# A change to a kernel

A Trainium2 kernel in Tile for eight cores. Each change is traced through the code before it is run; then its result is given, and at the end why.

## The inputs

From the reference program:

~~~python
kernel_name = 'mk_decoder_postln_d1_seqx_r8_4bc967'
~~~

The reference program's inputs, by name, type and shape, before any split over the cores:

~~~text
x: bfloat16 [32, 64, 512]
ctx_4096: bfloat16 [32, 64, 512]
L0_xattn_Wq: bfloat16 [512, 64]
L0_xattn_Wk: bfloat16 [512, 64]
L0_xattn_Wv: bfloat16 [512, 64]
L0_xattn_Wo: bfloat16 [64, 512]
L0_xattn_bo: bfloat16 [64]
L0_xattn_g: bfloat16 [1, 64, 1]
L0_ffn_w_gate: bfloat16 [1376, 512]
L0_ffn_w_up: bfloat16 [1376, 512]
L0_ffn_w_down: bfloat16 [512, 1376]
~~~

## The kernel

This version passes the check below. Parts that the changes do not touch are left out, as marked.

~~~python
# ... lines 1 to 5 stand in the diff
I16 = mybir.dt.int16
A = mybir.AluOpType
F = mybir.ActivationFunctionType
X = mybir.AxisListType
EIGHT = ("core_a", "core_b", "hbm")
GROUPS = [list(range(8))]
FFN, HID, NG = 1376, 512, 43
LIMIT = 128 * (32 + 2 * 512)
# ... lines 14 to 23 left out
class Plan:
    def __init__(self, banks, given=()):
        self.given, self.base = set(given), 0
        self.ops, self.last_w, self.readers, self.banks = [], {}, {}, banks
    def op(self, eng, dur, fn, r=(), w=(), lat=60, take=(), boost=0):
        i = len(self.ops)
        deps = set()
        for tok in r:
            if tok in self.last_w:
                deps.add(self.last_w[tok])
            else:
                assert tok in self.given, tok
        for tok in w:
            deps.update(self.readers.get(tok, ()))
            if tok in self.last_w:
                deps.add(self.last_w[tok])
        for tok in r:
            self.readers.setdefault(tok, []).append(i)
        for tok in w:
            self.last_w[tok] = i
            self.readers[tok] = []
        deps.discard(i)
        self.ops.append(dict(i=i, eng=eng, dur=dur, fn=fn, deps=deps, lat=lat, take=tuple(take), boost=boost + self.base, uses=set(r) | set(w)))
        return i
    def order(self):
        ops, n = self.ops, len(self.ops)
        succ = [[] for _ in ops]
        for o in ops:
            for d in o["deps"]:
                succ[d].append(o["i"])
        dist = [0.0] * n
        for i in reversed(range(n)):
            dist[i] = ops[i]["dur"] + ops[i]["lat"] + max((dist[k] for k in succ[i]), default=0.0)
        last_use = {}
        for o in ops:
            for tok in o["uses"]:
# ... lines 60 to 66 stand in the diff
        while ready_at:
            best = None
            for i, ra in ready_at.items():
                o = ops[i]
# ... lines 71 to 83 stand in the diff
            assert best is not None, "no bank is free"
            _, i, start = best
            o = ops[i]
            for k, ra in ready_at.items():
                p = ops[k]
                if p["eng"] == o["eng"] and not p["take"] and k != i:
                    st = max(ra, avail.get(p["eng"], 0.0))
# ... lines 91 to 104 stand in the diff
            done_at[i] = ends + o["lat"]
            for tok in o["uses"]:
# ... lines 107 to 113 stand in the diff
                if left[k] == 0:
                    ready_at[k] = max(done_at[d] for d in ops[k]["deps"])
        assert len(out) == n
        self.starts = {i: st for st, _, i in out}
        return [i for _, _, i in out]
    def emit(self):
        for i in self.order():
            self.ops[i]["fn"]()
class Direct:
    def op(self, eng, dur, fn, **kw):
        fn()
def dv(n, mode=1):
    return 70 + 1.042 * n / mode
def ac(n, aps=0):
    return 45 + 0.884 * n + 93 * aps
def kernel(tc, ins, outs):
    nc = tc.nc
# ... lines 131 to 137 stand in the diff
            if name not in tiles:
# ... lines 139 to 146 stand in the diff
        cx = T((128, 2, 512), BF, "cx")
        wqn = T((128, 4, 64), BF, "wqn")
        wkn = T((128, 4, 64), BF, "wkn")
        wvn = T((128, 4, 64), BF, "wvn")
        won = T((64, 512), BF, "won")
        bo2 = T((128, 1), BF, "bo2")
        g2 = T((128, 1), BF, "g2")
# ... lines 154 to 164 stand in the diff
        ld("xR", xR[:], x[:, :, :].rearrange("(s h) c l -> (h c) s l", h=2), lat=3500)
        wr = [ins["L0_ffn_w_gate"], ins["L0_ffn_w_up"]]
# ... lines 167 to 173 stand in the diff
        for i in range(2):
            ld("wgu%db" % i, wgu[0:48, i, 5], wr[i][640:688, :], lat=2500)
        ld("wvn", wvn[:], ins["L0_xattn_Wv"][:, :].rearrange("(j p) c -> p j c", p=128))
        ld("won", won[:], ins["L0_xattn_Wo"][:, :])
# ... lines 178 to 184 stand in the diff
        ident = T((128, 128), BF, "ident")
        ident2 = T((128, 128), BF, "ident2")
        bd = T((128, 16, 4, 32), BF, "bd")
        ones2 = T((128, 128), BF, "ones2")
# ... lines 189 to 193 left out
        negh = T((128, 1), F32, "negh")
        onef = T((128, 2), F32, "onef")
        wvo = T((65, 4, 2, 65), BF, "wvo")
        cT = T((128, 2, 4, 2, 65), BF, "cT")
# ... lines 198 to 204 stand in the diff
        P.op("POOL", 500, c_ident, w=["ident"], boost=90000)
        P.op("DVE", 100, lambda: v.tensor_scalar(out=ident2[:], in0=ident[:], scalar1=2.0, scalar2=None, op0=A.mult), r=["ident"], w=["ident2"])
        P.op("ACT", 1300, lambda: a.preload_act_table_set("natural_log_exp_and_others"), w=["table"], boost=80000)
        warm = T((128, 512), BF, "warm")
        P.op("DVE", 350, lambda: v.memset(warm[:].bitcast(F32), 0.0), w=["warm"], boost=90000)
        def c_warm():
            p_ = psum("pw")
            for _ in range(5):
                t.matmul(p_[:], warm[:, 0:128], warm[:], start=True, stop=True)
        P.op("PE", 2000, c_warm, r=["warm"], w=["pw"], take=["pw"], boost=90000)
        P.op("DVE", 1100, lambda: v.memset(bd[:].rearrange("p g l n -> p (g l n)").bitcast(F32), 0.0), w=["bd"], boost=80000)
        def c_small():
            g.memset(zb[:], 16 * 0.34657359027997264 + 2.0794415416798357)
            g.memset(epsb[:], 1e-5)
            g.memset(negh[:], -0.5)
# ... lines 220 to 222 left out
            for bh in range(2):
                for j in range(4):
                    for h2 in range(2):
                        c0 = 64 * (1 - bh)
                        g.memset(indd[64 * h2:64 * h2 + 64, bh, j, c0:c0 + 64].rearrange("p (r h) -> p r h", h=8)[:, :, 2 * j + h2], 1.0)
# ... lines 228 to 232 left out
        P.op("POOL", 2500, c_small, w=["small"], boost=30000)
        def c_zero():
            g.memset(WkT[64:128, 0, :], 0.0)
            g.memset(WkT[0:64, 1, :], 0.0)
        P.op("POOL", 1000, c_zero, w=["WkT0"], boost=60000)
        def c_zero2():
            g.memset(cT[:, :, :, :, 64:65], 1.0)
            g.memset(wvo[:], 0.0)
            g.memset(wvo[64:65, :, :, 64:65], 1.0)
        P.op("POOL", 700, c_zero2, w=["cT0", "wvo"], boost=30000)
        def c_zero3():
# ... lines 244 to 253 stand in the diff
        pe = T((128, 2, 32, 8), BF, "pe")
        pn = T((128, 2, 32, 8), BF, "pn")
        pt = T((128, 16, 32), BF, "pt")
        mx, sm = T((128, 16), F32, "mx"), T((128, 16), F32, "sm")
# ... lines 258 to 261 left out
        for hf in range(2):
            def s1_scores(hf=hf):
                psum("sc%d" % hf)
# ... lines 265 to 268 left out
            P.op("PE", 1050, s1_scores, r=["xT"], w=["sc%d" % hf], take=["sc%d" % hf], boost=B1)
        P.op("DVE", 1130, lambda: v.tensor_copy(out=xTl[:, 0:32, :], in_=xT[:, :, 0:32].rearrange("c b l -> c l b")), r=["xT"], w=["xTl0"], boost=B1 + 20000)
        P.op("POOL", 1130, lambda: g.tensor_copy(out=xTl[:, 32:64, :], in_=xT[:, :, 32:64].rearrange("c b l -> c l b")), r=["xT"], w=["xTl1"], boost=B1)
        def s1_xt():
            xtp = psum("xtp", (128, 16, 64), BF)
            for gi in range(16):
                t.transpose(xtp[:, gi, :], xTl[:, 4 * gi:4 * gi + 4, :].rearrange("c l b -> c (l b)"), ident[0:64, 0:64])
        P.op("PE", 900, s1_xt, r=["xTl0", "xTl1", "ident"], w=["xtp"], take=["xtp"], boost=B1 - 10000)
        P.op("ACT", 950, lambda: a.copy(out=XT[:], in_=bank["xtp"][:]), r=["xtp", "table"], w=["XT"], boost=50000)
        for hf in range(2):
            h_ = str(hf)
            gs_ = slice(8 * hf, 8 * hf + 8)
            P.op("DVE", dv(256), lambda hf=hf, gs_=gs_: v.tensor_reduce(out=mx[:, gs_], in_=scv(hf), axis=X.X, op=A.max), r=["sc" + h_], w=["mx" + h_], boost=B1)
            P.op("DVE", dv(256), lambda hf=hf, gs_=gs_: v.tensor_tensor(out=sd[:, gs_], in0=scv(hf), in1=mx[:, gs_].unsqueeze(2).to_broadcast([128, 8, 32]), op=A.subtract), r=["sc" + h_, "mx" + h_], w=["sd" + h_], boost=B1)
            P.op("ACT", ac(256), lambda hf=hf, gs_=gs_: a.activation(out=pe[:, hf].rearrange("p m g -> p g m"), in_=sd[:, gs_], func=F.Exp, scale=0.125), r=["sd" + h_, "table"], w=["pe" + h_], boost=B1)
            P.op("DVE", dv(256), lambda hf=hf, gs_=gs_: v.tensor_reduce(out=sm[:, gs_], in_=pe[:, hf].rearrange("p m g -> p g m"), axis=X.X, op=A.add), r=["pe" + h_], w=["sm" + h_], boost=B1)
# ... lines 285 to 288 left out
            P.op("DVE", dv(256, 2), lambda hf=hf, gs_=gs_: v.tensor_tensor(out=pn[:, hf], in0=pe[:, hf], in1=smb[:, gs_].unsqueeze(1).to_broadcast([128, 32, 8]), op=A.mult), r=["pe" + h_, "smb" + h_], w=["pn" + h_], boost=B1)
# ... lines 290 to 297 left out
                        (v if en == "DVE" else g).tensor_copy(out=o_, in_=i_)
                P.op(en, du, s1_bd, r=["pt" + h_, "bd"], w=["bd%d%d" % (hf, l4)], boost=B1)
        def c_zero5():
            g.memset(M[:].rearrange("p b j h o -> p (b j h o)").bitcast(F32), 0.0)
            g.memset(WqS[:].rearrange("p b q -> p (b q)").bitcast(F32), 0.0)
            for bh in range(2):
                for q in range(2):
                    r0 = 64 * (1 - bh) + 32 * q
                    ap = WqS[r0:r0 + 32, bh, :].rearrange("p (h d) -> p h d", d=64)
                    g.affine_select(out=ap, in_=ap, pattern=[[-1, 8], [0, 64]], compare_op=A.not_equal, fill=-1.0, base=0, channel_multiplier=1)
        M = T((128, 4, 4, 2, 64), BF, "M")
        P.op("POOL", 4000, c_zero5, r=["xTl1"], w=["M0", "WqS0"], boost=20000)
        ysend = T((128, 16, 64), BF, "ysend")
        for hf in range(2):
            def s1_x2(hf=hf):
                p_ = psum("mg%d" % hf)
                t.matmul(p_[:].rearrange("p (n l) -> p n l", n=16), ident2[:], xR[:, :, 32 * hf:32 * hf + 32], start=True, stop=False, skip_group_check=True)
            P.op("PE", 250, s1_x2, r=["ident2", "xR"], w=["mg%d" % hf], take=["mg%d" % hf], boost=B1)
            def s1_msg(hf=hf):
                mgv = bank["mg%d" % hf][:].rearrange("p (n g l) -> p g n l", n=16, g=8)
                for gg in range(8):
                    for bh in range(2):
                        rhs = bd[:, 8 * hf + gg].rearrange("p l (n h) -> p h n l", h=2)[:, bh]
                        t.matmul(mgv[64 * bh:64 * bh + 64, gg], XT[:, 8 * hf + gg, :], rhs, start=False, stop=True, skip_group_check=True)
            P.op("PE", 650, s1_msg, r=["XT", "bd%d0" % hf, "bd%d1" % hf, "bd%d2" % hf, "bd%d3" % hf, "mg%d" % hf], w=["mgx%d" % hf], boost=B1)
            for q, en in enumerate(("ACT", "DVE")):
                def s1_y(hf=hf, q=q):
                    o_ = ysend[:, 8 * q:8 * q + 8, 32 * hf:32 * hf + 32]
                    i_ = bank["mg%d" % hf][:].rearrange("p (n l) -> p n l", n=16)[:, 8 * q:8 * q + 8]
                    if q == 0:
                        a.copy(out=o_, in_=i_)
                    else:
                        v.tensor_copy(out=o_, in_=i_)
                P.op(en, 330, s1_y, r=["mgx%d" % hf, "mg%d" % hf], w=["y%d%d" % (hf, q)], boost=B1)
        yrec = T((128, 8, 2, 64), BF, "yrec")
        def exch(dst, src, stream, acq, **kw):
            with tc.collective(replica_groups=GROUPS, shared_outs=[acq], sems=1, stream=stream) as cc:
                (rs,) = cc.sems
                inc = cc.remote_dma_broadcast_einops(dst, src, remote_sem=rs, **kw)
# ... lines 337 to 349 stand in the diff
                    if eng == "ACT":
# ... lines 351 to 359 stand in the diff
                g.tensor_copy(out=WqS[sl, h, :], in_=WqT[sl, h, :])
        P.op("POOL", 1000, c_wqs, r=["Twqn", "WqS0"], w=["WqS"])
        WoT = T((128, 4, 64), BF, "WoT")
        def c_wo():
            p_ = psum("pwo", (128, 1024), BF)
            for j in range(4):
                t.transpose(p_[:, 64 * j:64 * j + 64], won[:, 128 * j:128 * j + 128], ident[0:64, 0:64])
        P.op("PE", 250, c_wo, r=["won", "ident"], w=["pwo"], take=["pwo"])
        P.op("DVE", 200, lambda: v.tensor_scalar(out=WoT[:].rearrange("p j o -> p (j o)"), in0=bank["pwo"][:, 0:256], scalar1=0.125, scalar2=None, op0=A.mult), r=["pwo"], w=["WoT"])
        def c_wvo():
            for h2 in range(2):
                p_ = psum("pv%d" % h2)
                for j in range(4):
                    t.matmul(p_[0:64, 64 * j:64 * j + 64], wvn[64 * h2:64 * h2 + 64, j, :], WoT[64 * h2:64 * h2 + 64, j, :], start=True, stop=True)
        P.op("PE", 500, c_wvo, r=["wvn", "WoT"], w=["pv0", "pv1"], take=["pv0", "pv1"])
        for h2 in range(2):
            P.op("DVE", 340, lambda h2=h2: v.tensor_copy(out=wvo[0:64, :, h2, 0:64], in_=bank["pv%d" % h2][0:64, 0:256].rearrange("p (j o) -> p j o", j=4)), r=["pv%d" % h2, "wvo"], w=["wvo%d" % h2])
        rkall = T((128, 4, 4), F32, "rkall")
        def k_m(P, b):
            pr, bh = b // 2, b % 2
            gs = T((65, 512), BF, "gs%d" % b)
            P.op("DVE", dv(512), lambda: v.tensor_copy(out=gs[:], in_=bank["gt%d%d" % (pr, bh)][0:65, :]), r=["gt%d%d" % (pr, bh)], w=["gs%d" % b])
            def mm():
                mp = psum("mp%d" % b, (128, 4, 65))
                for j in range(4):
                    for h2 in range(2):
                        t.matmul(mp[64 * h2:64 * h2 + 64, j, :], gs[:, 128 * j + 64 * h2:128 * j + 64 * h2 + 64], wvo[:, j, h2, :], start=True, stop=True)
            P.op("PE", 350, mm, r=["gs%d" % b, "wvo0", "wvo1"], w=["mp%d" % b], take=["mp%d" % b])
# ... lines 388 to 393 stand in the diff
                    t.transpose(p_[:, 128 * nt:128 * nt + 128], cx[:, pr, 128 * nt:128 * nt + 128], ident[:])
            P.op("PE", 300, c_ct, r=["cx", "ident"], w=["pct%d" % pr], take=["pct%d" % pr])
            P.op("DVE", 350, lambda pr=pr: v.tensor_copy(out=cT[:, pr, :, :, 0:64], in_=bank["pct%d" % pr][:, 0:512].rearrange("p (n h c) -> p n h c", n=4, h=2)), r=["pct%d" % pr, "cT0"], w=["cT%d" % pr])
            for nt in range(4):
                for bh in range(2):
                    k_ = "%d%d%d" % (pr, nt, bh)
                    ke = T((128, 512), BF, "ke" + k_) if pr == 0 else None
                    if pr == 0:
                        bank["ke" + k_] = ke
                    kt = bank["ke0%d%d" % (nt, bh)]
                    def k_proj(pr=pr, nt=nt, bh=bh, k_=k_):
                        t.matmul(psum("kp" + k_)[:], cx[:, pr, 128 * nt:128 * nt + 128], WkT[:, bh, :], start=True, stop=True)
                    P.op("PE", 225, k_proj, r=["cx", "Twkn"], w=["kp" + k_], take=["kp" + k_])
                    P.op("ACT", ac(512), lambda k_=k_, kt=kt: a.activation(out=kt[:], in_=bank["kp" + k_][:], func=F.Exp), r=["kp" + k_, "table"], w=["ke%d%d" % (nt, bh)])
                    def k_g(pr=pr, nt=nt, bh=bh, kt=kt):
                        if nt == 0:
                            psum("gt%d%d" % (pr, bh))
                        t.matmul(bank["gt%d%d" % (pr, bh)][0:65, :], cT[:, pr, nt, bh, :], kt[:], start=(nt == 0), stop=(nt == 3))
                    gt = "gt%d%d" % (pr, bh)
# ... lines 413 to 428 stand in the diff
        BW = 15000
        for i in range(2):
            nm = "w%d" % i
            wv_ = wgu[:, i].rearrange("p r (q j) -> p (r q) j", j=32)
            am = T((128, 24), BF, "am" + nm)
            P.op("DVE", dv(768), lambda am=am, wv_=wv_: v.tensor_reduce(out=am[:], in_=wv_, axis=X.X, op=A.max, apply_absolute_value=True), r=["wgu%da" % i, "wgu%db" % i], w=["am" + nm], boost=BW)
            pw, iv = scales(P, nm, am, 24, BW)
            zw = T((128, 768), BF, "z" + nm)
            zv = zw[:].rearrange("p (q j) -> p q j", j=32)
            P.op("POOL", 1500, lambda zv=zv, wv_=wv_, iv=iv: g.tensor_tensor(out=zv, in0=wv_, in1=bcj(iv[:], 24), op=A.mult), r=["iv" + nm], w=["z" + nm], boost=BW)
            rounding(P, "z" + nm, zw[:], 768, BW)
            P.op("POOL", 1500, lambda zv=zv, pw=pw: g.tensor_tensor(out=zv, in0=zv, in1=bcj(pw[:], 24), op=A.mult), r=["pw" + nm], w=["z" + nm], boost=BW)
            def w_t(zw=zw, i=i):
                p_ = psum("pwt%d" % i, (128, 1024), BF)
                for r_ in range(6):
                    rows = 128 if r_ < 5 else 48
                    t.transpose(p_[:, 128 * r_:128 * r_ + rows], zw[0:rows, 128 * r_:128 * r_ + 128], ident[0:rows, 0:rows])
            P.op("PE", 400, w_t, r=["z" + nm, "ident"], w=["pwt%d" % i], take=["pwt%d" % i], boost=BW)
            P.op("DVE", 440, lambda i=i: v.tensor_copy(out=wsend[:, i], in_=bank["pwt%d" % i][:, 0:688]), r=["pwt%d" % i], w=["ws%d" % i], boost=BW)
        wg = T((128, 2, 8, 688), BF, "wg")
        P.op("POOL", 60, lambda: exch(wg[:], wsend[:], "wg", wg[:], repeat="R p t f -> S p t R f"), r=["ws0", "ws1"], w=["wg"], lat=9500, boost=BW)
        amd = T((128, 22), BF, "amd")
        P.op("DVE", dv(704), lambda: v.tensor_reduce(out=amd[:], in_=wd[:], axis=X.X, op=A.max, apply_absolute_value=True), r=["wd0", "wd1"], w=["amd"])
        pwd, ivd = scales(P, "d", amd, 22)
        zd = T((128, 22, 32), BF, "zd")
        P.op("POOL", 1450, lambda: g.tensor_tensor(out=zd[:], in0=wd[:], in1=bcj(ivd[:], 22), op=A.mult), r=["ivd"], w=["zd"])
        rounding(P, "zd", zd[:].rearrange("p q j -> p (q j)"), 704)
        P.op("DVE", dv(704), lambda: v.tensor_tensor(out=qd[:].rearrange("p j q -> p q j"), in0=zd[:], in1=bcj(pwd[:], 22), op=A.mult), r=["zd", "pwd"], w=["qd"])
# ... lines 457 to 473 left out
        wdn = T((128, 8, 11, 64), BF, "wdn")
        P.op("POOL", 60, lambda: exch(wdn[:].rearrange("p R c o -> p R (c o)"), dsend[:].rearrange("p c o -> p (c o)"), "wd", wdn[:], repeat="R p f -> S p R f"), r=["dsend"], w=["wdn"], lat=5500)
        bog, bof, gf = T((128, 1), F32, "bog"), T((128, 1), F32, "bof"), T((128, 1), F32, "gf")
# ... lines 477 to 481 left out
        def norm(P, nm, src, tok, dst, dtok, n_apply):
            st, ag, ln_ = T((128, 6), F32, "st" + nm), T((128, 2), F32, "ag" + nm), T((128, 1), F32, "ln" + nm)
# ... lines 484 to 488 left out
                P.op("DVE", n_apply, lambda o_=o_, i_=i_: v.tensor_scalar(out=o_, in0=i_, scalar1=ag[:, 0:1], scalar2=ln_[:], op0=A.subtract, op1=A.mult), r=[tok, "ln" + nm, "ag" + nm], w=[dtok])
        x1s, x2s, yos, oalls = [], [], [], []
        for pr in range(2):
# ... lines 492 to 495 left out
        def q_fast(P, pr):
            p_ = str(pr)
            yv = yrec[:, :, pr, :]
            x1f = x1s[pr]
            norm(P, "a" + p_, yv, "yrec", [(T((128, 8, 64), BF, "x1" + p_)[:], yv)], "x1" + p_, 330)
            R = T((128, 2, 512), BF, "R" + p_)
            def q_r():
                g.tensor_copy(out=R[0:64, 0], in_=x1f[0:64])
                g.tensor_copy(out=R[64:128, 1], in_=x1f[64:128])
            P.op("POOL", 1000, q_r, r=["x1" + p_], w=["Rx" + p_])
            Ed = [T((128, 512), BF, "Ed%d%d" % (pr, i)) for i in range(3)]
            En = [T((128, 512), BF, "En%d%d" % (pr, i)) for i in range(3)]
            lnd, lb = T((128, 512), F32, "lnd" + p_), T((128, 512), BF, "lb" + p_)
            for i in range(8):
                j, bh = i // 2, i % 2
                k_ = "%d%d" % (pr, i)
                e, et = Ed[i % 3], "Ed%d%d" % (pr, i % 3)
                P.op("PE", 265, lambda j=j, bh=bh, k_=k_: t.matmul(psum("qp" + k_)[:], WqT[:, bh, 128 * j:128 * j + 128], x1f, start=True, stop=True), r=["Twqn", "x1" + p_], w=["qp" + k_], take=["qp" + k_])
                P.op("ACT", ac(512), lambda e=e, k_=k_: a.activation(out=e[:], in_=bank["qp" + k_][:], func=F.Exp), r=["qp" + k_], w=[et])
                def q_d(i=i, j=j, bh=bh, e=e):
                    if i == 0:
                        psum("dn" + p_)
                    t.matmul(bank["dn" + p_][:], indd[:, bh, j], e[:], start=(i == 0), stop=(i == 7))
                P.op("PE", 265, q_d, r=[et, "small"] + (["dn" + p_] if i else []), w=["dn" + p_], take=[] if i else ["dn" + p_])
            P.op("ACT", ac(512), lambda: a.activation(out=lnd[:], in_=bank["dn" + p_][:], func=F.Ln), r=["dn" + p_], w=["lnd" + p_])
            P.op("DVE", dv(512, 2), lambda: v.tensor_copy(out=lb[:], in_=lnd[:]), r=["lnd" + p_], w=["lb" + p_])
            for bh in range(2):
                sl = slice(64 * (1 - bh), 64 * (1 - bh) + 64)
                P.op("DVE", dv(512), lambda sl=sl, bh=bh: v.scalar_tensor_tensor(out=R[sl, bh], in0=lb[sl], scalar=nmask[sl], in1=lnd[sl], op0=A.mult, op1=A.add), r=["lb" + p_, "lnd" + p_, "small"], w=["Rl%d%d" % (pr, bh)])
            fl = T((128, 512), BF, "fl" + p_)
            P.op("POOL", 1200, lambda: g.tensor_tensor(out=lnd[:], in0=lb[:], in1=lb[:], op=A.mult), r=["Rl%d0" % pr, "Rl%d1" % pr, "lb" + p_], w=["lnd" + p_], boost=-20000)
            P.op("POOL", 1850, lambda: g.tensor_scalar(out=fl[:], in0=lnd[:], scalar1=1560.0, scalar2=None, op0=A.is_le), r=["lnd" + p_], w=["fl" + p_], boost=-20000)
            for i in range(8):
                j, bh = i // 2, i % 2
                k_ = "%d%d" % (pr, i)
                e, et = En[i % 3], "En%d%d" % (pr, i % 3)
                P.op("PE", 265, lambda j=j, bh=bh, k_=k_: t.matmul(psum("qn" + k_)[:], WqS[:, bh, 128 * j:128 * j + 128], R[:, bh], start=True, stop=True), r=["WqS", "Rx" + p_, "Rl%d%d" % (pr, bh)], w=["qn" + k_], take=["qn" + k_])
                P.op("ACT", ac(512), lambda e=e, k_=k_: a.activation(out=e[:], in_=bank["qn" + k_][:], func=F.Exp), r=["qn" + k_], w=[et])
                def q_o(i=i, j=j, bh=bh, e=e):
                    if i == 0:
                        psum("ot" + p_)
                    t.matmul(bank["ot" + p_][:], M[:, 2 * pr + bh, j].rearrange("p h o -> p (h o)"), e[:], start=(i == 0), stop=(i == 7))
                P.op("PE", 265, q_o, r=[et, "M%d" % (2 * pr + bh)] + (["ot" + p_] if i else []), w=["ot" + p_], take=[] if i else ["ot" + p_])
        def k_safe(b):
            pr, bh = b // 2, b % 2
            et = T((128, 4, 512), BF, "et")
            for j in range(4):
                ks, pp = psum("ks"), psum("kst", (128, 1024), BF)
                nm, e = T((128, 1), F32, "nmx"), T((128, 512), BF, "esafe")
# ... lines 545 to 547 left out
                for nt in range(4):
                    t.transpose(pp[:, 128 * nt:128 * nt + 128], e[:, 128 * nt:128 * nt + 128], ident[:])
                v.tensor_copy(out=et[:, :, 128 * j:128 * j + 128], in_=pp[:, 0:512].rearrange("p (n q) -> p n q", n=4))
            gt = psum("gt%d%d" % (pr, bh))
            for nt in range(4):
                t.matmul(gt[0:65, :], cT[:, pr, nt, bh, :], et[:, nt, :], start=(nt == 0), stop=(nt == 3))
        def q_safe(pr):
            ot = psum("ot%d" % pr)
            ET = T((128, 4, 512), BF, "et")
            for bh in range(2):
                for nt in range(4):
                    qs, pp = psum("ks"), psum("kst", (128, 1024), BF)
                    m8, e, sd8 = T((128, 8), F32, "m8"), T((128, 512), BF, "esafe"), T((128, 512), F32, "sd8")
                    t.matmul(qs[:], x1s[pr][:, 128 * nt:128 * nt + 128], WqT[:, bh, :], start=True, stop=True)
                    h8 = lambda ap: ap.rearrange("p (h d) -> p h d", d=64)
                    v.tensor_reduce(out=m8[:], in_=h8(qs[:]), axis=X.X, op=A.max)
                    v.tensor_tensor(out=h8(sd8[:]), in0=h8(qs[:]), in1=m8[:].unsqueeze(2).to_broadcast([128, 8, 64]), op=A.subtract)
                    a.activation(out=sd8[:], in_=sd8[:], func=F.Exp)
                    v.tensor_reduce(out=m8[:], in_=h8(sd8[:]), axis=X.X, op=A.add)
                    v.reciprocal(out=m8[:], in_=m8[:])
                    v.tensor_tensor(out=h8(e[:]), in0=h8(sd8[:]), in1=m8[:].unsqueeze(2).to_broadcast([128, 8, 64]), op=A.mult)
                    for j in range(4):
                        t.transpose(pp[:, 128 * j:128 * j + 128], e[:, 128 * j:128 * j + 128], ident[:])
                    v.tensor_copy(out=ET[:, :, 128 * nt:128 * nt + 128], in_=pp[:, 0:512].rearrange("p (j n) -> p j n", j=4))
                for j in range(4):
                    t.matmul(ot[:], M[:, 2 * pr + bh, j].rearrange("p h o -> p (h o)"), ET[:, j, :], start=(bh == 0 and j == 0), stop=(bh == 1 and j == 3))
        def post(P, pr):
            p_ = str(pr)
            x1f, x2 = x1s[pr], x2s[pr]
# ... lines 577 to 583 stand in the diff
            P.op("ACT", ac(512, 1), lambda lns=lns, rr=rr: a.activation(out=rr[:], in_=lns[:], func=F.Exp, scale=-0.5, bias=zb[:]), r=["lns" + p_, "small"], w=["rr" + p_])
# ... lines 585 to 640 stand in the diff
                        pp = psum("pt" + nm, (128, 1024), BF)
# ... lines 642 to 673 stand in the diff
        def f_ok():
            rk_ = rkall[:].rearrange("p b j -> p (b j)")
            g.tensor_scalar(out=okf[:, 2:18], in0=rk_, scalar1=2.0 ** -57, scalar2=None, op0=A.is_ge)
            g.tensor_scalar(out=okf[:, 18:34], in0=rk_, scalar1=2.0 ** 57, scalar2=None, op0=A.is_le)
        P.op("POOL", 200, f_ok, r=["rk0", "rk1", "rk2", "rk3"], w=["okf"])
        for pr in range(2):
            def f_cnt(pr=pr):
                p_ = psum("cn%d" % pr)
                for k in range(4):
                    t.matmul(p_[:, 0:1], tiles["fl%d" % pr][:, 128 * k:128 * k + 128], onef[:, 1:2].bitcast(BF)[:, 0:1], start=(k == 0), stop=(k == 3))
            P.op("PE", 200, f_cnt, r=["fl%d" % pr, "small"], w=["cn%d" % pr], take=["cn%d" % pr])
            P.op("DVE", 70, lambda pr=pr: v.tensor_copy(out=okf[:, pr:pr + 1], in_=bank["cn%d" % pr][:, 0:1]), r=["cn%d" % pr], w=["ok%d" % pr])
        P.op("PE", 200, lambda: t.matmul(psum("ok")[0:1, 0:34], onef[:, 0:1], okf[:], start=True, stop=True), r=["okf", "ok0", "ok1", "small"], w=["ok"], take=["ok"])
        def f_sum():
# ... lines 688 to 696 stand in the diff
                k_m(D, b)
# ... lines 698 to 705 stand in the diff
        P2.emit()
~~~

## The check

Each version is built for the chip and then run in the instruction-level simulator with its race detector on. The run must end, and the outputs must be finite and agree with the reference within bounds. A version can fail by a data race, a semaphore race, a deadlock, NaN or inf, wrong values, a read of memory that it has not written, or a refusal by the build. The simulator fills memory that was never written with NaN and refuses most reads of bytes that still belong to an earlier tile. Tile gives a tile its slot at its first write; tiles of one tag take their slots in the order in which the code first writes them, while other ready work may be reordered; a deadlock over slots is found when the kernel is built. The race detector takes semaphore waits and drains, with what follows from them, as order. Queue order serves between TensorE's matmuls and transposes, except in the row-tile case below; on another engine it does not order a compute instruction's write after an earlier compute instruction's read, whatever the distance. It also counts as data races, when nothing orders them, two engines on one PSUM bank and 32-partition quadrant, reads included; two matmuls from different row tiles of one tiling mode into one bank and quadrant; and two Pool instructions in which different Q7 cores both read or both write the same 16 partitions, the cores being counted from each operand's start partition. A wait on an engine's compute instruction covers its earlier compute instructions. Most reads of SBUF or PSUM bytes last written under another tensor's name are refused, padding included.

## Change 1, to the kernel above

~~~diff
--- before.py
+++ after.py
@@ -1,5 +1,6 @@
 from concourse import mybir
 import concourse.bass as bass
+from concourse.dve_ops import TENSOR_MUL_SAT
 BF = mybir.dt.bfloat16
 F32 = mybir.dt.float32
 F32R = mybir.dt.float32r
@@ -60,7 +61,8 @@
                 last_use.setdefault(tok, []).append(o["i"])
         taken = {tok for o in ops for tok in o["take"]}
         pending = {tok: len(set(last_use[tok])) for tok in taken}
-        free, frees = self.banks, []
+        free = [(0.0, b) for b in range(self.banks)]
+        self.bank_of = {}
         avail, done_at, left = {}, {}, [len(o["deps"]) for o in ops]
         ready_at = {i: 0.0 for i in range(n) if left[i] == 0}
         out = []
@@ -71,13 +73,9 @@
                 start = max(ra, avail.get(o["eng"], 0.0))
                 need = len(o["take"])
                 if need:
-                    fr = sorted(frees)
-                    if free >= need:
-                        pass
-                    elif free + len(fr) >= need:
-                        start = max(start, fr[need - free - 1])
-                    else:
+                    if len(free) < need:
                         continue
+                    start = max(start, sorted(free)[need - 1][0])
                 key = (start, -(dist[i] + o["boost"]), i)
                 if best is None or key < best[0]:
                     best = (key, i, start)
@@ -91,14 +89,10 @@
                     if st < start + 0.35 * o["dur"] and dist[k] + p["boost"] > dist[i] + o["boost"] + 1500:
                         i, start = k, st
                         o = ops[i]
-            need = len(o["take"])
-            while need:
-                if free:
-                    free -= 1
-                else:
-                    frees.sort()
-                    frees.pop(0)
-                need -= 1
+            for tok in o["take"]:
+                bk = min(free)
+                free.remove(bk)
+                self.bank_of[tok] = bk[1]
             ends = start + o["dur"]
             avail[o["eng"]] = ends
             del ready_at[i]
@@ -107,7 +101,7 @@
                 if tok in pending:
                     pending[tok] -= 1
                     if pending[tok] == 0:
-                        frees.append(done_at[i])
+                        free.append((done_at[i], self.bank_of[tok]))
             out.append((start, len(out), i))
             for k in succ[i]:
                 left[k] -= 1
@@ -131,7 +125,7 @@
     v, g, a, t, s = nc.vector, nc.gpsimd, nc.scalar, nc.tensor, nc.sync
     x, ctx = ins["x"], ins["ctx_4096"]
     out = outs[0]
-    P = Plan(7)
+    P = Plan(8)
     with tc.sbuf_pool(name="sb", bufs=1) as sb, tc.psum_pool(name="ps", bufs=1) as ps, tc.manual_schedule():
         tiles = {}
         def T(shape, dt, name):
@@ -139,8 +133,13 @@
                 tiles[name] = sb.tile(list(shape), dt, name=name)
             return tiles[name]
         bank = {}
+        plan, turn = [P], [0]
         def psum(tok, shape=(128, 512), dt=F32):
-            bank[tok] = ps.tile(list(shape), dt, name="bank", tag="bank", bufs=8)
+            if plan[0] is None:
+                n, turn[0] = turn[0], (turn[0] + 1) % 8
+            else:
+                n = plan[0].bank_of[tok]
+            bank[tok] = ps.tile(list(shape), dt, name="bank%d" % n, tag="bank%d" % n, bufs=1)
             return bank[tok]
         xT = T((64, 32, 64), BF, "xT")
         xR = T((128, 16, 64), BF, "xR")
@@ -154,11 +153,11 @@
         wgu = T((128, 2, 6, 128), BF, "wgu")
         wd = T((128, 22, 32), BF, "wd")
         DMA = 2000
-        def load(eng, name, dur, lat, dst, src):
-            P.op(name, dur, lambda: eng.dma_start(out=dst, in_=src), w=[dst_tok[0]], lat=lat)
+        order = [2000000]
         def ld(tok, dst, src, eng="SP", dur=560, lat=2000, w=None):
             e = {"SP": s, "ACT": a, "POOL": g}[eng]
-            P.op(eng, dur, lambda: e.dma_start(out=dst, in_=src), w=[tok], lat=lat, boost=50000)
+            order[0] -= 10000
+            P.op(eng, dur, lambda: e.dma_start(out=dst, in_=src), w=[tok], lat=lat, boost=order[0])
         ld("xT", xT[:], x[:, :, :].rearrange("b c l -> c b l"))
         ld("wkn", wkn[:], ins["L0_xattn_Wk"][:, :].rearrange("(j p) c -> p j c", p=128))
         ld("cx", cx[:], ctx[:, :, :].rearrange("(p h) c n -> (h c) p n", h=2))
@@ -167,7 +166,7 @@
         def c_zero0():
             g.memset(wgu[32:64, :, 5], 0.0)
             g.memset(wgu[64:128, :, 5], 0.0)
-            g.memset(wd[64:128, 21:22], 0.0)
+            g.memset(wd[64:128, 0:1], 0.0)
         P.op("POOL", 600, c_zero0, w=["wgu0b", "wgu1b", "wd1"], boost=90000)
         for i in range(2):
             ld("wgu%da" % i, wgu[:, i, 0:5], wr[i][0:640, :].rearrange("(r p) c -> p r c", p=128), lat=3500)
@@ -178,7 +177,7 @@
         ld("wqn", wqn[:], ins["L0_xattn_Wq"][:, :].rearrange("(j p) c -> p j c", p=128))
         wdr = ins["L0_ffn_w_down"][:, :].rearrange("p (g j) -> p g j", j=32)
         ld("wd0", wd[0:64], wdr[:, 0:22])
-        ld("wd1", wd[64:128, 0:21], wdr[:, 22:43])
+        ld("wd1", wd[64:128, 1:22], wdr[:, 22:43])
         for h in range(2):
             ld("bo%d" % h, bo2[64 * h:64 * h + 64], ins["L0_xattn_bo"][:].rearrange("(c o) -> c o", o=1))
             ld("g%d" % h, g2[64 * h:64 * h + 64], ins["L0_xattn_g"][:, :, :].rearrange("a c o -> (a c) o"))
@@ -198,7 +197,6 @@
         WqT = T((128, 2, 512), BF, "WqT")
         WkT = T((128, 2, 512), BF, "WkT")
         qd = T((128, 32, 22), BF, "qd")
-        hh = [T((128, 2, 32, 22), BF, "hh%d" % p) for p in range(2)]
         def c_ident():
             g.memset(ident[:], 1.0)
             g.affine_select(out=ident[:], in_=ident[:], pattern=[[-1, 128]], compare_op=A.is_equal, fill=0.0, base=0, channel_multiplier=1)
@@ -244,10 +242,6 @@
             g.memset(WqT[64:128, 0, :], 0.0)
             g.memset(WqT[0:64, 1, :], 0.0)
         P.op("POOL", 1000, c_zero3, w=["WqT0"], boost=55000)
-        def c_zero4():
-            for p_ in range(2):
-                g.memset(hh[p_][:, 1, :, 21:22], 0.0)
-        P.op("POOL", 200, c_zero4, w=["hpad"])
         B1 = 100000
         xTl = T((64, 64, 32), BF, "xTl")
         XT = T((128, 16, 64), BF, "XT")
@@ -337,13 +331,13 @@
                 cc.wait_inc(rs, inc, acquire=[acq])
         P.op("POOL", 60, lambda: exch(yrec[:].rearrange("p R q l -> p R (q l)"), ysend[:].rearrange("p (S q) l -> p S (q l)", S=8), "y", yrec[:], rearrange="R p S f -> S p R f"),
              r=["y00", "y01", "y10", "y11"], w=["yrec"], lat=2500, boost=B1)
-        def c_wt(w_, tok, dst, btok, eng):
+        def c_wt(w_, tok, dst, btok, eng, bo):
             def pe_():
                 p_ = psum("p" + tok, (128, 1024), BF)
                 for h in range(2):
                     for j in range(4):
                         t.transpose(p_[64 * h:64 * h + 64, 128 * j:128 * j + 128], w_[:, j, :], ident[:])
-            P.op("PE", 500, pe_, r=[tok, "ident"], w=["p" + tok], take=["p" + tok])
+            P.op("PE", 500, pe_, r=[tok, "ident"], w=["p" + tok], take=["p" + tok], boost=bo)
             def ev():
                 for h in range(2):
                     sl = slice(64 * h, 64 * h + 64)
@@ -351,9 +345,9 @@
                         a.copy(out=dst[sl, h, :], in_=bank["p" + tok][sl, 0:512])
                     else:
                         v.tensor_copy(out=dst[sl, h, :], in_=bank["p" + tok][sl, 0:512])
-            P.op(eng, 1000 if eng == "ACT" else 700, ev, r=["p" + tok, btok, "table"], w=["T" + tok])
-        c_wt(wkn, "wkn", WkT, "WkT0", "ACT")
-        c_wt(wqn, "wqn", WqT, "WqT0", "DVE")
+            P.op(eng, 1000 if eng == "ACT" else 700, ev, r=["p" + tok, btok, "table"], w=["T" + tok], boost=bo)
+        c_wt(wkn, "wkn", WkT, "WkT0", "ACT", 95000)
+        c_wt(wqn, "wqn", WqT, "WqT0", "DVE", 45000)
         def c_wqs():
             for h in range(2):
                 sl = slice(64 * h, 64 * h + 64)
@@ -388,6 +382,7 @@
             P.op("DVE", 120, lambda: v.reciprocal(out=rkall[:, b, :], in_=bank["mp%d" % b][:, :, 64]), r=["mp%d" % b], w=["rk%d" % b])
             P.op("DVE", 340, lambda: v.tensor_tensor(out=M[:, b, :, bh, :], in0=bank["mp%d" % b][:, :, 0:64], in1=rkall[:, b, :].unsqueeze(2).to_broadcast([128, 4, 64]), op=A.mult), r=["mp%d" % b, "rk%d" % b, "M0"], w=["M%d" % b])
         for pr in range(2):
+            P.base = 45000 - 3000 * pr
             def c_ct(pr=pr):
                 p_ = psum("pct%d" % pr, (128, 1024), BF)
                 for nt in range(4):
@@ -413,16 +408,18 @@
                     P.op("PE", 225, k_g, r=["ke%d%d" % (nt, bh), "cT%d" % pr] + ([gt] if nt else []), w=[gt], take=[gt] if nt == 0 else [])
             for bh in range(2):
                 k_m(P, 2 * pr + bh)
+        P.base = 0
         def scales(P, nm, am, G, bo=0):
             pw, iv = T((128, G), BF, "pw" + nm), T((128, G), BF, "iv" + nm)
             P.op("DVE", 80, lambda: v.tensor_scalar(out=am[:], in0=am[:], scalar1=2.0 ** -100, scalar2=None, op0=A.max), w=["am" + nm], boost=bo)
             P.op("DVE", 80, lambda: v.tensor_scalar(out=pw[:].bitcast(I16), in0=am[:].bitcast(I16), scalar1=0x7F80, scalar2=None, op0=A.bitwise_and), r=["am" + nm], w=["pw" + nm], boost=bo)
             P.op("DVE", 80, lambda: v.tensor_scalar(out=iv[:].bitcast(I16), in0=pw[:].bitcast(I16), scalar1=-1.0, scalar2=32512.0, op0=A.mult, op1=A.add), r=["pw" + nm], w=["iv" + nm], boost=bo)
             return pw, iv
-        def rounding(P, tok, z, n, bo=0):
+        def rounding(P, tok, z, n, bo=0, clamp=True):
             P.op("DVE", dv(n, 4), lambda: v.tensor_scalar(out=z.bitcast(I16), in0=z.bitcast(I16), scalar1=MAGIC, scalar2=MAGIC, op0=A.add, op1=A.subtract), w=[tok], boost=bo)
             P.op("DVE", dv(n, 4), lambda: v.tensor_scalar(out=z, in0=z, scalar1=192.0, scalar2=192.0, op0=A.add, op1=A.subtract), w=[tok], boost=bo)
-            P.op("DVE", dv(n, 4), lambda: v.tensor_scalar(out=z, in0=z, scalar1=1.875, scalar2=-1.875, op0=A.min, op1=A.max), w=[tok], boost=bo)
+            if clamp:
+                P.op("DVE", dv(n, 4), lambda: v.tensor_scalar(out=z, in0=z, scalar1=1.875, scalar2=-1.875, op0=A.min, op1=A.max), w=[tok], boost=bo)
         def bcj(ap, G):
             return ap.unsqueeze(2).to_broadcast([ap.shape[0], G, 32])
         wsend = T((128, 2, 688), BF, "wsend")
@@ -577,7 +574,10 @@
             zg, sq, rr, y2 = (T((128, 512), BF, n_ + p_) for n_ in ("zg", "sq", "rr", "y2"))
             lns = T((128, 512), F32, "lns" + p_)
             P.op("ACT", ac(512, 1), lambda pr=pr, sq=sq: a.activation(out=sq[:], in_=bank["ot%d" % pr][:], func=F.Square, bias=bof[:]), r=["ot" + p_, "bog"], w=["sq" + p_])
-            P.op("DVE", 720, lambda pr=pr, zg=zg: v.tensor_scalar(out=zg[:], in0=bank["ot%d" % pr][:], scalar1=gf[:], scalar2=bog[:], op0=A.mult, op1=A.add), r=["ot" + p_, "bog"], w=["zg" + p_])
+            if pr == 0:
+                P.op("DVE", 720, lambda: v.tensor_scalar(out=zg[:], in0=bank["ot%d" % pr][:], scalar1=gf[:], scalar2=bog[:], op0=A.mult, op1=A.add), r=["ot" + p_, "bog"], w=["zg" + p_])
+            else:
+                P.op("ACT", 664, lambda: a.activation(out=zg[:], in_=bank["ot%d" % pr][:], func=F.Identity, scale=gf[:], bias=bog[:]), r=["ot" + p_, "bog"], w=["zg" + p_], boost=-3000)
             P.op("PE", 225, lambda pr=pr, sq=sq: t.matmul(psum("ss%d" % pr)[:], ones2[:], sq[:], start=True, stop=True), r=["sq" + p_, "small"], w=["ss" + p_], take=["ss" + p_])
             P.op("DVE", dv(512), lambda pr=pr, lns=lns: v.tensor_scalar(out=lns[:], in0=bank["ss%d" % pr][:], scalar1=1e-24, scalar2=None, op0=A.max), r=["ss" + p_], w=["lns" + p_])
             P.op("ACT", ac(512), lambda lns=lns: a.activation(out=lns[:], in_=lns[:], func=F.Ln, scale=65536.0), w=["lns" + p_])
@@ -585,56 +585,58 @@
             P.op("DVE", dv(512, 2), lambda zg=zg, rr=rr: v.tensor_tensor(out=rr[:], in0=zg[:], in1=rr[:], op=A.mult), r=["zg" + p_], w=["rr" + p_])
             P.op("DVE", dv(512, 2), lambda y2=y2, rr=rr, x1f=x1f: v.tensor_tensor(out=y2[:], in0=rr[:], in1=x1f, op=A.add), r=["rr" + p_, "x1" + p_], w=["y2" + p_])
             norm(P, "b" + p_, y2[:], "y2" + p_, [(x2[:], y2[:])], "x2" + p_, 330)
-        def ffn(P, pr):
+        def quant(P, pr):
             p_ = str(pr)
-            x2, yo = x2s[pr], yos[pr]
+            x2 = x2s[pr]
             x2v = x2[:].rearrange("p (q j) -> p q j", j=32)
             am2 = T((128, 16), BF, "amx" + p_)
-            P.op("DVE", dv(512), lambda am2=am2, x2v=x2v: v.tensor_reduce(out=am2[:], in_=x2v, axis=X.X, op=A.max, apply_absolute_value=True), r=["x2" + p_], w=["amx" + p_])
+            P.op("DVE", dv(512), lambda: v.tensor_reduce(out=am2[:], in_=x2v, axis=X.X, op=A.max, apply_absolute_value=True), r=["x2" + p_], w=["amx" + p_])
             pw2, iv2 = scales(P, "x" + p_, am2, 16)
             z2 = T((128, 512), BF, "z2" + p_)
             z2v = z2[:].rearrange("p (q j) -> p q j", j=32)
-            P.op("DVE", dv(512), lambda z2v=z2v, x2v=x2v, iv2=iv2: v.tensor_tensor(out=z2v, in0=x2v, in1=bcj(iv2[:], 16), op=A.mult), r=["x2" + p_, "ivx" + p_], w=["z2" + p_])
-            rounding(P, "z2" + p_, z2[:], 512)
-            P.op("DVE", dv(512), lambda z2v=z2v, pw2=pw2: v.tensor_tensor(out=z2v, in0=z2v, in1=bcj(pw2[:], 16), op=A.mult), r=["pwx" + p_], w=["z2" + p_])
-            def f_xt(z2=z2, pr=pr):
+            P.op("DVE", dv(512), lambda: v.custom_op(TENSOR_MUL_SAT, out=z2v, in0=x2v, in1=bcj(iv2[:], 16), s0=1.875, s1=-1.875), r=["x2" + p_, "ivx" + p_], w=["z2" + p_])
+            rounding(P, "z2" + p_, z2[:], 512, clamp=False)
+            P.op("DVE", dv(512), lambda: v.tensor_tensor(out=z2v, in0=z2v, in1=bcj(pw2[:], 16), op=A.mult), r=["pwx" + p_], w=["z2" + p_])
+            def f_xt():
                 pp = psum("pxt%d" % pr, (128, 1024), BF)
                 for k in range(4):
                     t.transpose(pp[:, 128 * k:128 * k + 128], z2[:, 128 * k:128 * k + 128], ident[:])
             P.op("PE", 300, f_xt, r=["z2" + p_, "ident"], w=["pxt" + p_], take=["pxt" + p_])
             xq = T((128, 4, 128), BF, "xq" + p_)
-            P.op("ACT", ac(512), lambda xq=xq, pr=pr: a.copy(out=xq[:].rearrange("p k t -> p (k t)"), in_=bank["pxt%d" % pr][:, 0:512]), r=["pxt" + p_], w=["xq" + p_])
-            hv = hh[pr]
+            P.op("ACT", ac(512), lambda: a.copy(out=xq[:].rearrange("p k t -> p (k t)"), in_=bank["pxt%d" % pr][:, 0:512]), r=["pxt" + p_], w=["xq" + p_])
+        def ffn(P, pr):
+            p_ = str(pr)
+            x2, yo, xq = x2s[pr], yos[pr], tiles["xq%d" % pr]
+            hv = T((128, 2, 32, 22), BF, "hv" + p_)
             zh = T((128, 2, 32, 22), BF, "zh" + p_)
-            amh = T((128, 2, 22), BF, "amh" + p_)
             hq = T((128, 11, 128), BF, "hq" + p_)
+            P.op("PE", 225, lambda: t.matmul(psum("dp%d" % pr)[:], ident[:], x2[:], start=True, stop=False, skip_group_check=True), r=["x2" + p_, "ident"], w=["dp" + p_], take=["dp" + p_])
             for c in range(4):
-                hf, g0 = c // 2, 11 * (c % 2)
-                n = 11 if c < 3 else 10
-                fw = 32 * n
+                hf, j0 = c // 2, 16 * (c % 2)
                 k_ = "%d%d" % (pr, c)
                 for i in range(2):
-                    def f_mm(i=i, c=c, k_=k_, fw=fw, xq=xq):
+                    def f_mm(i=i, hf=hf, j0=j0, k_=k_):
                         pp = psum("%s%s" % ("gu"[i], k_))
                         for k in range(4):
-                            rhs = wg[:, i, 2 * k:2 * k + 2].rearrange("p h f -> p (h f)")[:, 352 * c:352 * c + fw]
-                            t.matmul(pp[:, 0:fw], xq[:, k, :], rhs, start=(k == 0), stop=(k == 3))
-                    P.op("PE", 620, f_mm, r=["xq" + p_, "wg"], w=["%s%s" % ("gu"[i], k_)], take=["%s%s" % ("gu"[i], k_)])
-                sg = T((128, 352), BF, "sg" + k_)
-                P.op("ACT", ac(fw), lambda sg=sg, k_=k_, fw=fw: a.activation(out=sg[:, 0:fw], in_=bank["g" + k_][:, 0:fw], func=F.Silu), r=["g" + k_], w=["sg" + k_])
-                P.op("DVE", dv(fw), lambda sg=sg, k_=k_, fw=fw, hv=hv, hf=hf, g0=g0, n=n: v.tensor_tensor(
-                    out=hv[:, hf].rearrange("p j q -> p q j")[:, g0:g0 + n],
-                    in0=sg[:, 0:fw].rearrange("p (q j) -> p q j", j=32),
-                    in1=bank["u" + k_][:, 0:fw].rearrange("p (q j) -> p q j", j=32), op=A.mult), r=["sg" + k_, "u" + k_, "hpad"], w=["h" + k_])
+                            w_ = wg[:, i, 2 * k:2 * k + 2].rearrange("p h f -> p (h f)").rearrange("p (q j) -> p j q", j=32)
+                            t.matmul(pp[:, 0:352], xq[:, k, :], w_[:, j0:j0 + 16, 21 * hf:21 * hf + 22], start=(k == 0), stop=(k == 3))
+                    P.op("PE", 720, f_mm, r=["xq" + p_, "wg"], w=["%s%s" % ("gu"[i], k_)], take=["%s%s" % ("gu"[i], k_)])
+                sg, su = T((128, 352), BF, "sg" + k_), T((128, 352), BF, "su" + k_)
+                hc = hv[:, hf, j0:j0 + 16].rearrange("p j q -> p (j q)")
+                P.op("ACT", ac(352), lambda sg=sg, k_=k_: a.activation(out=sg[:], in_=bank["g" + k_][:, 0:352], func=F.Silu), r=["g" + k_, "stable"], w=["sg" + k_])
+                P.op("ACT", ac(352), lambda su=su, k_=k_: a.copy(out=su[:], in_=bank["u" + k_][:, 0:352]), r=["u" + k_], w=["su" + k_])
+                en, eo, du = ("POOL", g, 800) if pr == 0 else ("DVE", v, 255)
+                P.op(en, du, lambda eo=eo, hc=hc, sg=sg, su=su: eo.tensor_tensor(out=hc, in0=sg[:], in1=su[:], op=A.mult), r=["sg" + k_, "su" + k_], w=["h" + k_])
                 if c % 2 == 1:
                     nm = "h%d%d" % (pr, hf)
                     hs = ["h%d%d" % (pr, c - 1), "h" + k_]
                     amf = T((128, 22), BF, "am" + nm)
-                    P.op("DVE", dv(704), lambda hv=hv, hf=hf, amf=amf: v.tensor_reduce(out=amf[:], in_=hv[:, hf].rearrange("p j q -> p q j"), axis=X.X, op=A.max, apply_absolute_value=True), r=hs, w=["am" + nm])
+                    P.op("DVE", dv(704), lambda hf=hf, amf=amf: v.tensor_reduce(out=amf[:], in_=hv[:, hf].rearrange("p j q -> p q j"), axis=X.X, op=A.max, apply_absolute_value=True), r=hs, w=["am" + nm])
                     pwh, ivh = scales(P, nm, amf, 22)
-                    P.op("DVE", dv(704, 2), lambda hv=hv, hf=hf, zh=zh, ivh=ivh: v.tensor_tensor(out=zh[:, hf], in0=hv[:, hf], in1=ivh[:].unsqueeze(1).to_broadcast([128, 32, 22]), op=A.mult), r=hs + ["iv" + nm], w=["z" + nm])
+                    en, eo, du = ("POOL", g, 1550) if pr == 0 else ("DVE", v, dv(704, 2))
+                    P.op(en, du, lambda eo=eo, hf=hf, ivh=ivh: eo.tensor_tensor(out=zh[:, hf], in0=hv[:, hf], in1=ivh[:].unsqueeze(1).to_broadcast([128, 32, 22]), op=A.mult), r=hs + ["iv" + nm], w=["z" + nm])
                     rounding(P, "z" + nm, zh[:, hf].rearrange("p j q -> p (j q)"), 704)
-                    P.op("DVE", dv(704, 2), lambda hf=hf, zh=zh, pwh=pwh: v.tensor_tensor(out=zh[:, hf], in0=zh[:, hf], in1=pwh[:].unsqueeze(1).to_broadcast([128, 32, 22]), op=A.mult), r=["pw" + nm], w=["z" + nm])
+                    P.op(en, du, lambda eo=eo, hf=hf, pwh=pwh: eo.tensor_tensor(out=zh[:, hf], in0=zh[:, hf], in1=pwh[:].unsqueeze(1).to_broadcast([128, 32, 22]), op=A.mult), r=["pw" + nm], w=["z" + nm])
                     c0, c1 = (0, 5) if hf == 0 else (5, 11)
                     zf = zh[:].rearrange("p h j q -> p (h j q)")
                     def f_ht(zf=zf, c0=c0, c1=c1, nm=nm):
@@ -642,32 +644,32 @@
                         for cc in range(c0, c1):
                             t.transpose(pp[:, 128 * (cc - c0):128 * (cc - c0) + 128], zf[:, 128 * cc:128 * cc + 128], ident[:])
                     P.op("PE", 60 * (c1 - c0), f_ht, r=["z%s" % nm, "zh%d0" % pr, "ident"], w=["pt" + nm], take=["pt" + nm])
-                    P.op("ACT", ac(128 * (c1 - c0)), lambda hq=hq, c0=c0, c1=c1, nm=nm: a.copy(out=hq[:, c0:c1].rearrange("p c t -> p (c t)"), in_=bank["pt" + nm][:, 0:128 * (c1 - c0)]), r=["pt" + nm], w=["hq" + nm])
-                    def f_dn(hq=hq, c0=c0, c1=c1, pr=pr):
-                        if c0 == 0:
-                            psum("dp%d" % pr)
+                    P.op("ACT", ac(128 * (c1 - c0)), lambda c0=c0, c1=c1, nm=nm: a.copy(out=hq[:, c0:c1].rearrange("p c t -> p (c t)"), in_=bank["pt" + nm][:, 0:128 * (c1 - c0)]), r=["pt" + nm], w=["hq" + nm])
+                    def f_dn(c0=c0, c1=c1):
                         for cc in range(c0, c1):
-                            t.matmul(bank["dp%d" % pr][:].rearrange("p (R o) -> p R o", R=8), hq[:, cc, :], wdn[:, :, cc, :], start=(cc == 0), stop=(cc == 10))
-                    P.op("PE", 225 * (c1 - c0), f_dn, r=["hq" + nm, "wdn"] + (["dp" + p_] if hf else []), w=["dp" + p_], take=[] if hf else ["dp" + p_])
-            y3 = T((128, 512), F32, "y3" + p_)
-            P.op("DVE", dv(512), lambda y3=y3, pr=pr, x2=x2: v.tensor_tensor(out=y3[:], in0=bank["dp%d" % pr][:], in1=x2[:], op=A.add), r=["dp" + p_, "x2" + p_], w=["y3" + p_])
+                            t.matmul(bank["dp%d" % pr][:].rearrange("p (R o) -> p R o", R=8), hq[:, cc, :], wdn[:, :, cc, :], start=False, stop=(cc == 10), skip_group_check=True)
+                    P.op("PE", 225 * (c1 - c0), f_dn, r=["hq" + nm, "wdn", "dp" + p_], w=["dp" + p_])
             st, ag, rs_ = T((128, 6), F32, "stc" + p_), T((128, 2), F32, "agc" + p_), T((128, 1), F32, "rsc" + p_)
-            P.op("DVE", dv(512), lambda st=st, y3=y3: v.bn_stats(out=st[:], in_=y3[:]), r=["y3" + p_], w=["stc" + p_])
-            P.op("DVE", 80, lambda st=st, ag=ag: v.bn_aggr(out=ag[:], in_=st[:]), r=["stc" + p_], w=["agc" + p_])
-            P.op("DVE", 80, lambda rs_=rs_, ag=ag: v.tensor_scalar(out=rs_[:], in0=ag[:, 1:2], scalar1=1e-5, scalar2=None, op0=A.add), r=["agc" + p_], w=["rsc" + p_])
-            P.op("POOL", 510, lambda rs_=rs_: g.tensor_tensor(out=rs_[:], in0=rs_[:], in1=negh[:], op=A.pow), r=["small"], w=["rsc" + p_])
-            P.op("DVE", 460, lambda yo=yo, y3=y3, ag=ag, rs_=rs_: v.tensor_scalar(out=yo[:], in0=y3[:], scalar1=ag[:, 0:1], scalar2=rs_[:], op0=A.subtract, op1=A.mult), r=["y3" + p_, "agc" + p_, "rsc" + p_], w=["yo" + p_])
+            P.op("DVE", dv(512), lambda: v.bn_stats(out=st[:], in_=bank["dp%d" % pr][:]), r=["dp" + p_], w=["stc" + p_])
+            P.op("DVE", 80, lambda: v.bn_aggr(out=ag[:], in_=st[:]), r=["stc" + p_], w=["agc" + p_])
+            P.op("DVE", 80, lambda: v.tensor_scalar(out=rs_[:], in0=ag[:, 1:2], scalar1=1e-5, scalar2=None, op0=A.add), r=["agc" + p_], w=["rsc" + p_])
+            P.op("POOL", 510, lambda: g.tensor_tensor(out=rs_[:], in0=rs_[:], in1=negh[:], op=A.pow), r=["small"], w=["rsc" + p_])
+            P.op("DVE", 600, lambda: v.tensor_scalar(out=yo[:], in0=bank["dp%d" % pr][:], scalar1=ag[:, 0:1], scalar2=rs_[:], op0=A.subtract, op1=A.mult), r=["dp" + p_, "agc" + p_, "rsc" + p_], w=["yo" + p_])
         def send(P, pr):
             p_, oall, yo = str(pr), oalls[pr], yos[pr]
             P.op("POOL", 60, lambda: exch(oall[:], yo[:], "o" + p_, oall[:], repeat="R p f -> S p R f"), r=["yo" + p_], w=["oall" + p_], lat=3500)
             ov = out[:, :, :].rearrange("(R q h) c l -> q (h c) R l", q=2, h=2)[pr]
             P.op("SP", 560, lambda: s.dma_start(out=ov, in_=oall[:]), r=["oall" + p_], w=["out" + p_], lat=5000)
-        for pr in range(2):
-            P.base = 30000 * (1 - pr)
-            q_fast(P, pr)
-            post(P, pr)
         P.base = 30000
-        ffn(P, 0)
+        q_fast(P, 0)
+        P.base = 25000
+        q_fast(P, 1)
+        P.base = 20000
+        post(P, 0)
+        P.base = 15000
+        post(P, 1)
+        P.base = 10000
+        quant(P, 0)
         P.base = 0
         okf = T((128, 34), F32, "okf")
         oki = T((1, 1), I32, "oki")
@@ -688,9 +690,11 @@
             with nc.allow_low_precision(reason="a count of flags"):
                 v.tensor_reduce(out=oki[:], in_=bank["ok"][0:1, 0:34], axis=X.X, op=A.add)
         P.op("DVE", 100, f_sum, r=["ok"], w=["oki"])
+        val = []
+        P.op("LOAD", 0, lambda: val.append(nc.values_load(oki[:], min_val=0, max_val=LIMIT)), r=["oki", "ot1"], w=["val"])
         P.emit()
-        val = nc.values_load(oki[:], min_val=0, max_val=LIMIT)
-        with tc.If(val < LIMIT):
+        plan[0] = None
+        with tc.If(val[0] < LIMIT):
             D = Direct()
             for b in range(4):
                 k_safe(b)
@@ -698,8 +702,13 @@
             for pr in range(2):
                 q_safe(pr)
                 post(D, pr)
-            ffn(D, 0)
-        P2 = Plan(7, given=P.last_w)
+            quant(D, 0)
+        P2 = plan[0] = Plan(8, given=P.last_w)
+        P2.op("ACT", 1300, lambda: a.preload_act_table_set("silu_and_others"), w=["stable"])
+        P2.base = 20000
+        quant(P2, 1)
+        P2.base = 0
+        ffn(P2, 0)
         send(P2, 0)
         ffn(P2, 1)
         send(P2, 1)
~~~

### Trace

1. The diff, in order:
 - Import: adds `TENSOR_MUL_SAT`.
 - `Plan.order`: the bank count becomes a list `free` of (time, bank) pairs with a `bank_of` map.
 - `Plan(7)` becomes `Plan(8)`.
 - `psum`: the tag "bank" with `bufs=8` becomes tags `bank0` to `bank7` with `bufs=1`. A plan picks n, or `turn` does when `plan[0] is None`.
 - Loads: a descending boost per load.
 - `wd`: the pad group moves from column 21 to column 0 of partitions 64 to 127.
 - `hh`, `c_zero4` and "hpad" are removed.
 - `c_wt` gets a boost and the context loop a base.
 - `rounding` gets an optional clamp.
 - `post`: `zg` for pr=1 moves to ACT.
 - `ffn` is split into `quant` and `ffn`. Chunks become 16 j by 22 q, `su` is added, pr=0 products move to POOL, and x2 is added through PE.
 - Tail: the load of the flag enters the plan, the fallback uses `turn`, and P2 preloads the Silu table and starts with `quant(P2, 1)`.

2. Bank choice in a plan. `free` starts as 8 pairs. An op that takes k tokens needs `len(free) >= k`, and `bk = min(free)` gives each its bank. A bank returns only under `if pending[tok] == 0`, after every op that names the token has been placed in `out`. Could a tile then precede its predecessor's last use in emitted order? `emit` runs `order()` as returned, so the last use is emitted before the next `psum` on that bank. `c_wvo` takes pv0 and pv1, two distinct pairs, since each is removed from `free`. The printed plans close.

3. Pad move. `wd[64:128, 1:22]` receives `wdr[:, 22:43]`, 21 groups. Column 0 is zeroed by `g.memset(wd[64:128, 0:1], 0.0)`, a start at partition 64. Token "wd1" orders that memset before the load. For hf=1 `w_[:, j0:j0+16, 21*hf:21*hf+22]` covers q = 21 to 42, exactly 43 groups' end. Group 21 occurs in both halves, and its second copy meets zero weights. The sum is unchanged, and `hv` is full without a pad memset: 16 × 22 = 352 for j0 = 0 and 16.

4. Operands in `ffn`. `pp[:, 0:352]` is 1408 bytes, inside a 2 KiB bank. POOL reads `sg`, `su`, `hv`, `ivh`, `zh`, all SBUF; the PSUM reads are on ACT, with `a.copy` producing `su`. The Trainium skill (PSUM) forbids GpSimd any PSUM operand, and none is given. The POOL products cover all 128 partitions, so each Q7 core keeps its own 16.

5. Accumulation in "dp". `t.matmul(psum("dp%d" % pr)[:], ident[:], x2[:], start=True, stop=False, ...)` writes 512 columns and sets their bits; the eleven `f_dn` matmuls use `start=False` on the same columns. "dp" is read and written by each `f_dn`, so its order holds, and `bn_stats` reads after the last. The x2 addition survives.

6. Clamping. `TENSOR_MUL_SAT` with s0=1.875 and s1=-1.875 bounds z before rounding, and both limits lie on the rounded grid. The op's own definition is not printed, so no fault rests on it.

7. Fallback banks. With `plan[0] = None`, `n, turn[0] = turn[0], (turn[0] + 1) % 8`. `k_safe` per b makes 4 × 2 tiles ("ks", "kst"), then gt, then `k_m` makes mp: 10 calls. Is any of these held across eight further calls? ks and kst finish inside their j trip; gt is followed by mp and read by the copy to `gs`. Four such b advance `turn` by 40, back to 0. These close.

8. `q_safe(0)` then starts at turn 0: `ot = psum("ot%d" % pr)` is a tile of tag bank0. Each (bh, nt) makes two:
 - bh=0: nt=0 gives ks on 1, kst on 2; nt=1: 3, 4; nt=2: 5, 6; nt=3: ks on 7, kst on 0.
 - bh=1: nt=0: 1, 2; nt=1: 3, 4; nt=2: 5, 6; nt=3: ks on 7, kst on 0.
 
 Does the first return to bank0 hurt? At bh=0, nt=3 `ot` has no write yet, so it holds no slot. The kst is written by the transposes and read by `v.tensor_copy(out=ET...)`; after that the slot can be given up. `ot` is then first written by `t.matmul(ot[:], ..., start=(bh == 0 and j == 0), ...)`. That return closes because slots are given at first write.

9. The second return. After bh=0, `ot` holds bank0's only slot, with four of its eight matmuls done. At bh=1, nt=3 the kst of tag bank0 needs its first write, `t.transpose(pp[:, 128 * j:...], e[...], ident[:])`. With `bufs=1` that write needs the release of `ot`. The release follows every accessor of `ot`: the four bh=1 matmuls, which stand after that transpose and need the `ET` columns copied from that very kst, and the reads in `post(D, pr)`. Hence kst waits for `ot`'s release, `ot`'s last matmuls wait for `ET`, and `ET` waits for kst. No schedule breaks this cycle, as it follows data as well as order.

10. Does the condition in `tc.If(val[0] < LIMIT)` spare it? The body is built whether or not it runs, and slots are assigned at build. Under the old single tag with 8 buffers, kst could take any of the other seven slots; the fixed `bank0` tag removes that choice.

11. The rest. The flag load reads "oki" after `f_sum`, and naming "ot1" merely delays it. The Silu preload writes "stable" and each Silu reads it. `post(P, 1)` keeps `zg` on ACT with SBUF scale and bias and a PSUM input, a legal form. `quant(D, 0)` reuses the `xq0` name, written before `ffn` reads it.

12. Weighing. The layout, accumulation and plan changes hold. The cycle over bank0 in `q_safe` is certain and is met while slots are allotted, before any simulation. The forecast is a deadlock over slots found by the build.

Verdict before the run: it deadlocks (chance of passing: 7 in 100).

### Result

The version deadlocked.

~~~text
concourse.bass_interp.DeadlockException: Deadlock detected!
Tile bank0_1280 (needed by I-1288, InstMatmult from kernel.py::567) is waiting for a slot of tag 'bank0' (without tag= or offset=, a tile's tag is its name) of pool 'ps' (bufs=1); all of that tag's slots are held by bank0_1174.
If the tiles on a line above must be live at the same time, raise bufs= for their tag or give some of them another tag.
Core 0, ins I-1289, InstMatmult from kernel.py::567 deadlocked waiting for instruction I-1288, InstMatmult from kernel.py::567 to start in instruction I-1289
Core 0, ins I-1290, InstMatmult from kernel.py::567 deadlocked waiting for instruction I-1289, InstMatmult from kernel.py::567 to start in instruction I-1290
Core 0, ins I-1292, InstTensorCopy from kernel.py::568 deadlocked waiting for instruction I-1291, InstMatmult from kernel.py::567 to complete in instruction I-1292
Core 0, ins I-1292, InstTensorCopy from kernel.py::568 deadlocked waiting for instruction I-1288, InstMatmult from kernel.py::567 to complete in instruction I-1292
Core 0, ins I-1292, InstTensorCopy from kernel.py::568 deadlocked waiting for instruction I-1290, InstMatmult 
~~~

## Trying a fix

Step 9 found this fault. In the message, bank0_1280 is the kst tile of bh=1, nt=3, refused at I-1288, the transpose on line 567; bank0_1174 is ot, holding the only slot of bank0. The message is cut. The accumulating ot needs a bank outside the rotation.

~~~diff
--- before.py
+++ after.py
@@ -137,5 +137,8 @@
         def psum(tok, shape=(128, 512), dt=F32):
             if plan[0] is None:
-                n, turn[0] = turn[0], (turn[0] + 1) % 8
+                if tok.startswith("ot"):
+                    n = 7
+                else:
+                    n, turn[0] = turn[0], (turn[0] + 1) % 7
             else:
                 n = plan[0].bank_of[tok]
~~~

In the fallback, ot alone uses bank7, while the other tiles rotate over bank0 to bank6. The printed ks, kst, gt, mp, ss and pxt tiles are each finished before seven further calls, and post reads the first ot before q_safe(1) writes the second. The count stays at eight banks. The risk left is a second fault that the build never reached, in the custom multiply, the flag load inside the plan or the Silu preload; none shows in the printed lines. Chance of passing: 83 in 100.

The patched version passed the check.

The run confirms that the patched version builds and passes the check; it was not run on a chip. The patch cures the fault for the check: within the fallback only `ot` names bank7, so no tile that feeds its sums waits for its slot. The try's count of the other tiles passes over the left-out lines of `k_safe`; the build of the patched version bears it out. It gives up one bank of the fallback's rotation, seven in place of eight. No other printed place shows the slip: `gt` takes its bank after the `ks` and `kst` tiles of its round.

## Why change 1 failed

The rule is Tile's: a slot stays with its tile until the tile's last access, so an accumulator must not share a one-slot tag with a tile that is first written after the accumulator's first write and feeds its later sums. The message reports which tile waits and which holds the slot; its printed part does not show that `ot` in turn waits for kst, which follows from the code. In the passing kernel one tag `bank` with `bufs=8` let kst use another slot.

On a chip. The build stops while the instructions are being ordered, so no program exists and nothing reaches a chip.

The trace in hindsight. The forecast was right, and for the real cause. Steps 8 and 9 decided it. Step 4 has false words: "the PSUM reads are on ACT". In `ffn`, `v.bn_stats` and the last `v.tensor_scalar` read `bank["dp%d" % pr]` on DVE; no Pool operand is in PSUM, so its finding stands. Step 11's "keeps `zg` on ACT" is loose: the diff moves it there from DVE for pr=1, as step 1 says. Step 6 left the unprinted `TENSOR_MUL_SAT` open, and the pass of the patched version, which keeps it, settles that for the simulator. Step 7's count passes over left-out lines of `k_safe`; the tag in the message fits its result.

To carry over. When a shared tag with several buffers becomes fixed one-slot tags chosen by rotation, count the `psum` calls from a long-lived accumulator's own call on, and check whether the rotation returns to its slot between its first write and its last access, in code that feeds it. Include fallback arms, which are built whether or not they run.
